# A change to a kernel

A Trainium2 kernel in Tile. Each change is traced through the code before it is run; then its result is given, and at the end why.

## The inputs

From the reference program:

~~~python
kernel_name = 'mk_flamingo_gated_d2_seqx_r4_af06a6'
~~~

The reference program's inputs, by name, type and shape:

~~~text
x: float32 [2, 1024, 256]
ctx_2048: float32 [2, 77, 512]
mask_BxS2_if0: int32 [2, 77]
g_xattn: float32 [2]
g_ffn: float32 [2]
L0_xattn_W_in: float32 [256, 256]
L0_xattn_b_in: float32 [256]
L0_xattn_g_res: float32 [256]
L0_xattn_g_init: float32 [512]
L0_ffn_Wr: float32 [256, 8]
L0_ffn_br: float32 [8]
L0_ffn_W1: float32 [8, 256, 1024]
L0_ffn_b1: float32 [8, 1024]
L0_ffn_W2: float32 [8, 1024, 256]
L0_ffn_b2: float32 [8, 256]
L1_xattn_w_qkv: float32 [768, 256]
L1_xattn_w_proj: float32 [256, 256]
L1_xattn_b_proj: float32 [256]
L1_ffn_gate_w: float32 [32, 256]
L1_ffn_w1: float32 [32, 256, 192]
L1_ffn_w3: float32 [32, 256, 192]
L1_ffn_w2: float32 [32, 192, 256]
L1_ffn_e_bias: float32 [32]
~~~

## The kernel

This version passes the check below. Parts that the changes do not touch are left out, as marked.

~~~python
import math
from contextlib import ExitStack, nullcontext
import numpy as np
import concourse.bacc as bacc
import concourse.bass as bass
import concourse.tile as tile
from concourse import bass_utils, mybir
from concourse.bass import ds
F32 = mybir.dt.float32
F16 = mybir.dt.float16
BF16 = mybir.dt.bfloat16
I32 = mybir.dt.int32
AF = mybir.ActivationFunctionType
ALU = mybir.AluOpType
AX = mybir.AxisListType
PSUM = bass.MemoryType.PSUM
DRAM = bass.MemoryType.DRAM
P = 128
D = 256
S = 1024
# ... lines 21 to 30 left out
XA = 2
G0 = 4
LO0 = tuple(range(16))
STEPS = ((0,0),(0,1),(3,0),(3,1),(3,2),(3,3),(3,4),(3,5))
STAGE = (1, 2, 3, 4, 5, 6, 7, None)
# ... lines 36 to 43 stand in the diff
    for m in least:
        new = best + m
        for t in range(m + 1, cap // P + 1):
            c = (t - 1) * P + 1
            new[c:] = np.maximum(new[c:], best[:tokens + 1 - c] + t)
# ... lines 49 to 51 left out
FIXED0 = [(e, w) for e, n in enumerate(LEAST0) for w in range(n)]
# ... lines 53 to 58 left out
BIG = float(1 << 18)
EPS = 1e-5
NH, HD = 16, 16
NKT = S // P + 1
VW = 17
CLIM = 800.0
# ... lines 65 to 71 stand in the diff
C_H0 = C_E + 32
C_H1 = C_H0 + 4
C_N = C_H1 + 4
Q_WIN, Q_GR, Q_BIN, Q_GI, Q_BR, Q_G4, Q_EB, Q_BP, Q_WR, Q_GW, Q_B1, Q_N = (
    0, 512, 514, 770, 1026, 1034, 1038, 1070, 1326, 1342, 1406, 1470)
def make_consts():
# ... lines 78 to 84 stand in the diff
    dt = -math.log(-math.expm1(logp))
    a = math.exp(-dt)
    b = math.exp(logp)
    q = np.arange(NC2)
    d = q[None, :] - q[:, None]
    with np.errstate(over="ignore", under="ignore"):
        c[:NC2, C_LMT:C_LMT + NC2] = np.where(d >= 0, b * a ** np.maximum(d, 0).astype(np.float64), 0.0)
# ... lines 92 to 94 left out
    for at, e, least, n in ((C_H0, E0, LEAST0, 3), (C_H1, E1, LEAST1, 2)):
# ... lines 96 to 100 left out
def drain(g):
    for _ in g:
        pass
class Chain:
    def __init__(self, gens):
        self.gens = list(gens)
    def add(self, g):
        self.gens.append(g)
    def step(self):
        while self.gens:
            try:
                next(self.gens[0])
                return True
            except StopIteration:
                self.gens.pop(0)
        return False
    def rest(self):
        while self.step():
            pass
class Prog:
    def __init__(self, nc, tc, io, stop=None):
        self.nc, self.tc, self.io, self.stop = nc, tc, io, stop
        self.gather = None
    def rsqrt(self, pool, v, n):
        nc = self.nc
        y = pool.tile([P, n], F32, tag="nr_y", name="nr_y")
        t = pool.tile([P, n], I32, tag="nr_t", name="nr_t")
        a = pool.tile([P, n], F32, tag="nr_a", name="nr_a")
        nc.vector.tensor_scalar(t[:], v.bitcast(I32), 1, None, ALU.logical_shift_right)
        nc.vector.tensor_scalar(y[:].bitcast(I32), t[:], -1.0, float(0x5F3759DF), ALU.mult, ALU.add)
        for _ in range(3):
# ... lines 132 to 135 left out
    def stats(self, pool, xs, mul, add, bufs=None):
        nc = self.nc
        n = len(xs)
        mv = pool.tile([P, n, 2], F32, tag=f"ln_mv{bufs}", name="ln_mv", bufs=bufs)
        v = pool.tile([P, n], F32, tag="ln_v", name="ln_v")
        for i, x in enumerate(xs):
            st = pool.tile([P, 6], F32, tag="ln_st", name="ln_st")
            nc.vector.bn_stats(st[:], x)
            nc.vector.bn_aggr(mv[:, i, :], st[:])
        nc.vector.tensor_scalar(v[:], mv[:, :, 1], mul, add, ALU.mult, ALU.add)
        return mv, self.rsqrt(pool, v[:], n)
    def scale_of(self, pool, tot, n):
        nc = self.nc
        t = pool.tile([P, n], I32, tag="sc_t", name="sc_t")
        u = pool.tile([P, 2, n], I32, tag="sc_u", name="sc_u")
        sv = pool.tile([P, 2, n], I32, tag="sc_s", name="sc_s")
        f = pool.tile([P, n], F32, tag="sc_f", name="sc_f")
        nc.vector.tensor_copy(f[:], tot)
        nc.vector.tensor_scalar(t[:], f[:].bitcast(I32), 23, None, ALU.logical_shift_right)
        nc.vector.tensor_scalar(t[:], t[:], 1.0, None, ALU.add)
        nc.vector.tensor_scalar(t[:], t[:], 1, None, ALU.logical_shift_right)
# ... lines 157 to 160 left out
    def split3(self, pool, dst, src, shape, r=None):
# ... lines 162 to 165 left out
        nc.vector.tensor_tensor(r, src, dst[0], ALU.subtract)
        nc.vector.tensor_copy(dst[1], r)
        nc.vector.tensor_tensor(dst[2], r, dst[1], ALU.subtract)
    def setup(self, cp):
# ... lines 170 to 172 left out
        cst = cp.tile([P, C_N], F32, name="cst")
        par = cp.tile([P, Q_N], F32, name="par")
        self.cst, self.par = cst, par
        self.mi = cp.tile([NC2, 2], I32, name="mi")
        nc.sync.dma_start(self.mi[:], io["mask"])
        nc.sync.dma_start(cst[:], io["cst"])
# ... lines 179 to 181 left out
        self.ident = cst[:, C_ID:C_ID + P]
        self.ones = cst[:, C_ONE:C_ONE + P]
        self.lti = cst[:, C_LTI:C_LTI + P]
        self.pcol = cst[:, C_P:C_P + 1]
        idh = cp.tile([P, P], F16, name="idh")
# ... lines 187 to 193 stand in the diff
        nc.vector.tensor_copy(self.idb[:], self.ident)
        tg = cp.tile([P, 4], F32, name="tg")
        self.tg = tg
    def depool_common(self, cp, wp, pp, big):
        nc, cst, par = self.nc, self.cst, self.par
# ... lines 199 to 205 left out
        pb = pp.tile([NC2, 512], F32, tag="pm", name="pb", bufs=1)
        nc.tensor.matmul(pb[:, 0:2], self.lti[:NC2, :NC2], mf[:], start=True, stop=True)
# ... lines 208 to 210 left out
        nc.vector.tensor_scalar(ng[:], bi[:], 0.0, float(S), ALU.is_lt, ALU.mult)
# ... lines 212 to 216 left out
        bt = big[1][:NC2, 3072:3584].bitcast(F32)
        nc.vector.tensor_scalar(bt, par[:NC2, Q_BIN:Q_BIN + D], tg0[:NC2], None, ALU.mult)
# ... lines 219 to 226 left out
        nc.vector.tensor_scalar(ss[:], ss[:], 1.0 / 512, EPS, ALU.mult, ALU.add)
        r = self.rsqrt(wp, ss[:], 2)
        self.oh, self.dep = [], []
        return dict(cx=cx, bi=bi, io_t=io_t, p1=p1, bt=bt, r=r, big=big[1], r3=big[0][:NC2, 3072:3584].bitcast(F32))
    def depool(self, b, C, cp, wp, pp):
        nc, cst, par = self.nc, self.cst, self.par
# ... lines 233 to 235 left out
        bm = C["big"][:NC2, S:3 * S].bitcast(F32)
        for h in range(2):
            pc = pp.tile([NC2, 512], F32, tag="pth", name="pc", bufs=2)
            nc.tensor.matmul(pc[:], self.on16[:NC2, :NC2], hit[:, 512 * h:512 * h + 512], start=True, stop=True)
            nc.scalar.activation(bm[:, 512 * h:512 * h + 512], pc[:], AF.Sign)
        nc.vector.tensor_tensor_scan(bm, bm, bm, 0.0, ALU.add, ALU.bypass)
        nc.vector.tensor_scalar(bm, bm, 1.0, float(NC2), ALU.max, ALU.min)
        oh = cp.tile([NC2, S], BF16, name=f"oh{b}")
        nc.vector.tensor_scalar(oh[:], bm, C["p1"][:], None, ALU.is_equal)
        self.oh.append(oh)
# ... lines 246 to 248 left out
        pd = pp.tile([NC2, 512], F32, tag="pm", name="pd", bufs=1)
        nc.tensor.matmul(pd[:, :D], cst[:NC2, C_LMT:C_LMT + NC2], hp, start=True, stop=True)
        nc.vector.scalar_tensor_tensor(hp, pd[:, :D], tg0[:NC2], C["bt"], ALU.mult, ALU.add)
        dep = cp.tile([NC2, 3, D], BF16, name=f"dep{b}")
        self.split3(wp, [dep[:, q, :] for q in range(3)], hp, [NC2, D], C["r3"])
        self.dep.append(dep)
    def shift_scale(self, pool, mv, r, n, tag):
        nb = pool.tile([P, n], F32, tag=tag, name=tag, bufs=4)
        self.nc.vector.scalar_tensor_tensor(nb[:], mv[:, :, 0], -1.0, r, ALU.mult, ALU.mult)
        return nb
    def layer0_stats(self, tiles, wp):
        nc = self.nc
        mv, r = self.stats(wp, [self.x[:, i, :] for i in tiles], 1.0 + EPS, EPS * EPS, 4)
# ... lines 262 to 268 left out
        pt = pp.tile([P, 2, P], F32, tag="pt", name="pt", bufs=2)
# ... lines 270 to 273 left out
        py = pp.tile([P, D], F32, tag="py", name="py")
# ... lines 275 to 280 left out
    def router(self, g, R, wp, pp):
        nc, tc = self.nc, self.tc
        E, K = R["E"], R["K"]
        G = R["G"]
        tiles = list(range(G * g, G * g + G))
        mv, r = self.stats(wp, [self.x[:, i, :] for i in tiles], 1.0, EPS)
# ... lines 287 to 337 left out
        w = R["wp"].tile([P, G, E], F32, tag="w", name="w", bufs=NT // G if R["kind"] == "softmax" else 2)
# ... lines 339 to 374 left out
        wk = wp.tile([P, G, 3, K], F32, tag="wk", name="wk")
# ... lines 376 to 426 left out
    def prefill(self, R, zt, e=None):
# ... lines 428 to 441 left out
    def tables(self, R, cp, wp, pp):
        nc, cst = self.nc, self.cst
# ... lines 444 to 499 left out
        sp = wp.tile([P, NS], F32, tag="t_sp", name="t_sp")
# ... lines 501 to 555 left out
    def w0_prep(self, es, W, pp, tag="pw", bufs=1, after=None):
# ... lines 557 to 569 left out
        pt = pp.tile([P, m], F32, tag=tag, name="pt_w2", bufs=bufs)
# ... lines 571 to 604 left out
        self.gather = nc.gpsimd.indirect_dma_start(out=xg[:], out_offset=None, in_=R["xd"][:],
                                     in_offset=bass.IndirectOffsetOnAxis(ap=it[:, 0:1], axis=0))
# ... lines 607 to 621 left out
        pt = pp.tile([P, 4, P], F16, tag="pt", name="pt", bufs=1)
# ... lines 623 to 626 left out
        return dict(xg=xg, w1=w1, xt=xt, r=rs, fixed=fixed)
# ... lines 628 to 654 left out
        c.update(hh=hh, hl=hl, sc=sc, ix=ix)
# ... lines 656 to 661 left out
        py = pp.tile([P, 2, D], F32, tag="py", name="py", bufs=2)
# ... lines 663 to 673 left out
    def y_out(self, j, R, ix, y):
# ... lines 675 to 682 left out
        R["ysc"].append(b)
    def y_early(self, R, b, mine, other):
        if other in R["kinds"]:
            self.tc.declare_no_dep(b.ins, group=R["name"] + other, reason="the first batch's rows are in the first slots")
        self.tc.add_to_no_dep_group(R["name"] + mine, b.ins)
        R["kinds"].add(mine)
        if mine == "early":
            data = mybir.DependencyInfo(mybir.DependencyClass.Sync, mybir.DependencyReason.DATA)
            self.tc.add_manual_dep(b.ins, R["ysc"][R["first"] - 1].ins.name, data)
    def qkv_weights(self, A, cp, sp, pp, tag):
        nc, io = self.nc, self.io
        def stage(name):
            return sp.tile([P, 2048], F32, tag="wst", name=name)
# ... lines 696 to 701 left out
        yield
# ... lines 703 to 706 left out
        nc.vector.tensor_reduce(cn.rearrange("p h b -> p b h"), cs.rearrange("p b (h d) -> p b h d", h=NH), AX.X, ALU.add)
        cm = cx[:, 1568:1584]
        nc.vector.tensor_reduce(cm, cn, AX.X, ALU.max)
        pt = pp.tile([P, 512], F32, tag=tag, name="ct", bufs=1)
        nc.tensor.transpose(pt[:NH, 0:P], cm, self.ident)
        ch = cx[:NH, 1584:1585]
        nc.vector.tensor_reduce(ch, pt[:NH, 0:P], AX.X, ALU.max)
        dg = cx[:NH, 1600:1616]
        nc.vector.tensor_scalar(dg, self.ident[:NH, :NH], ch, None, ALU.mult)
        pt = pp.tile([P, 512], F32, tag=tag, name="cb", bufs=1)
        nc.tensor.matmul(pt[:, 0:NH], self.ones[:NH], dg, start=True, stop=True)
        nc.vector.tensor_copy(A["kb"][:], pt[:, 0:NH])
        yield
# ... lines 720 to 724 left out
        for k in range(2):
            nc.scalar.activation(sq, tv[:, k], AF.Square, accum_out=ss[:, k:k + 1])
            nc.vector.tensor_reduce(hs[:, k, :], sq[:, D:2 * D].rearrange("p (h d) -> p h d", h=NH), AX.X, ALU.add)
        yield
        pt = pp.tile([P, 512], F32, tag=tag, name="pt_q", bufs=1)
        for k in range(2):
            nc.tensor.matmul(pt[:, 0:1], self.ones, ss[:, k:k + 1], start=(k == 0), stop=(k == 1))
        for k in range(2):
            nc.tensor.matmul(pt[:, NH:2 * NH], self.ones, hs[:, k, :], start=(k == 0), stop=(k == 1))
        s, si = self.scale_of(cp, pt[:, 0:1], 1)
        A["inv"] = si
        nc.vector.scalar_tensor_tensor(A["kb"][:], pt[:, NH:2 * NH], 258.0, A["kb"][:], ALU.mult, ALU.max)
        yield
        for k in range(2):
            nc.scalar.activation(w16[:, k, 0, :], tv[:, k], AF.Identity, scale=s)
            nc.vector.scalar_tensor_tensor(w16[:, k, 1, :], tv[:, k], s, w16[:, k, 0, :], ALU.mult, ALU.subtract)
        nc.sync.dma_start(A["wqd"][:], w[:, 0:6 * D].bitcast(F16))
        yield
    def attn_weights(self, A, cp, tp):
        nc, io = self.nc, self.io
        A["w"] = cp.tile([P, 2, 2, 3 * D], F16, name="wqkv16")
        nc.sync.dma_start(A["w"][:].rearrange("p k s n -> p (k s n)"), A["wqd"][:])
        wpj = tp.tile([P, 2, D], F32, name="wproj", bufs=1)
        nc.sync.dma_start(wpj[:], io["w_projT"].rearrange("(k p) n -> p k n", p=P))
# ... lines 749 to 755 stand in the diff
        nc.sync.dma_start(cx[:NC2], self.io["ctx"].rearrange("b p d -> p b d"))
        A["cx"] = cx
        for b in range(2):
            V = cp.tile([P, NKT * NH * VW + 16], F32, name=f"vaug{b}")
            nc.gpsimd.memset(V[:, (NKT - 1) * NH * VW:], 0.0)
            Vv = V[:, 0:NKT * NH * VW].rearrange("p (t h d) -> p t h d", t=NKT, h=NH)
            if b:
                nc.gpsimd.memset(Vv[:, 0:NKT - 1, :, HD:VW], 1.0)
            else:
                nc.sync.dma_start(V[:, 0:(NKT - 1) * NH * VW], A["vd"][:])
# ... lines 766 to 772 stand in the diff
        kt = cp.tile([P, NKT, 4, KW], BF16, name="ksp")
        nc.gpsimd.memset(kt[:, NKT - 1], 0.0)
        nc.gpsimd.memset(kt[:, 0:NKT - 1, :, 96:KR], 1.0)
        nc.gpsimd.memset(kt[:NC2, NKT - 1, :, 96:KR], 1.0)
        A["qsp"], A["ksp"] = qt, kt
    def attn_qkv(self, b, j, mv, r, A, wp, pp, tags, bufs, xp=None):
        nc = self.nc
        x = self.x[:, 8 * b + j, :]
        m = j % mv.shape[1]
        xn = wp.tile([P, D], F32, tag="xna", name="xna", bufs=bufs)
        nc.vector.tensor_scalar(xn[:], x, mv[:, m, 0:1], r[:, m:m + 1], ALU.subtract, ALU.mult)
        xh = wp.tile([P, 2 * D], F16, tag="xha", name="xha", bufs=bufs)
        nc.vector.tensor_copy(xh[:, 0:D], xn[:])
        nc.vector.tensor_tensor(xh[:, D:2 * D], xn[:], xh[:, 0:D], ALU.subtract)
        yield
        pt = pp.tile([P, 4, P], F16, tag=tags[4], name="pt_a", bufs=tags[5])
# ... lines 789 to 792 left out
        yield
# ... lines 794 to 801 left out
        yield
# ... lines 803 to 807 left out
        qe = wp.tile([P, 512], F32, tag="qe", name="qe", bufs=bufs)
        if b:
            vo = A["V"][b][1][:, j, :, 0:HD]
        else:
            vt = wp.tile([P, NH, VW], F32, tag="vt", name="vt", bufs=bufs)
            nc.gpsimd.memset(vt[:, :, HD:VW], 1.0)
            vo = vt[:, :, 0:HD]
        vi = pv[:].rearrange("p (h d) -> p h d", h=NH)
        if b:
            nc.vector.tensor_scalar(qe[:], pq[:], inv, None, ALU.mult)
            nc.vector.tensor_scalar(vo, vi, inv, None, ALU.mult)
        else:
            nc.scalar.activation(qe[:], pq[:], AF.Identity, scale=inv)
            nc.scalar.activation(vo, vi, AF.Identity, scale=inv)
            nc.sync.dma_start(A["vd"][:, j * NH * VW:(j + 1) * NH * VW], vt[:].rearrange("p h d -> p (h d)"))
        sq = wp.tile([P, D], F32, tag="sqa", name="sqa", bufs=1)
        nc.gpsimd.tensor_tensor(sq[:], qe[:, 0:D], qe[:, 0:D], ALU.mult)
        nc.vector.tensor_reduce(A["qn"][b][:, j, :], sq[:].rearrange("p (h d) -> p h d", h=NH), AX.X, ALU.add)
        for s in range(2):
            nc.sync.dma_start(A["qkd"][b].rearrange("g p t s c -> p t s g c")[:, j, s],
                              qe[:, D * s:D * s + D].rearrange("p (g c) -> p g c", g=4))
# ... lines 829 to 851 stand in the diff
        if side == 0:
            sp, dst = A["qsp"], A["qT"][b, hg]
        else:
# ... lines 855 to 863 stand in the diff
            rc = wp.tile([P, 1, 4, HD], F32, tag="src", name="src", bufs=1)
            cs = A["cx"][:NC2, b:b + 1, 64 * hg:64 * hg + 64].rearrange("p t (h d) -> p t h d", h=4)
            parts.append((sp[:NC2, 8:9], cs, rc[:NC2]))
        for v, x, rr in parts:
            nc.vector.tensor_copy(v[:, :, :, 0:16], x)
            nc.vector.tensor_tensor(rr, x, v[:, :, :, 0:16], ALU.subtract)
            nc.vector.tensor_copy(v[:, :, :, 16:32], rr)
            if side == 0:
                nc.vector.tensor_tensor(v[:, :, :, 32:48], rr, v[:, :, :, 16:32], ALU.subtract)
# ... lines 873 to 875 left out
            else:
                nc.vector.tensor_tensor(v[:, :, :, 48:64], rr, v[:, :, :, 16:32], ALU.subtract)
# ... lines 878 to 880 left out
        yield
        if side == 0:
            c = A["cneg"][b][:, :, 4 * hg:4 * hg + 4]
            r1 = wp.tile([P, 8, 4], F32, tag="s3c", name="s3c")
            nc.vector.tensor_copy(sp[:, :, :, 96], c)
            nc.vector.tensor_tensor(r1[:], c, sp[:, :, :, 96], ALU.subtract)
            nc.vector.tensor_copy(sp[:, :, :, 97], r1[:])
            nc.vector.tensor_tensor(sp[:, :, :, 98], r1[:], sp[:, :, :, 97], ALU.subtract)
        for t0 in range(0, n, 2):
            m = min(2, n - t0)
            pt = pp.tile([KR, 2, 4, P], BF16, tag="pa", name="pt_h")
            for t in range(m):
                for h in range(4):
                    nc.tensor.transpose(pt[:, t, h, :], sp[:, t0 + t, h, 0:KR], self.idb[:])
            d = dst[:, :, P * t0:P * (t0 + m)].rearrange("p h (t c) -> p t h c", t=m)
            (nc.scalar.copy if act and (t0 // 2) % 2 else nc.vector.tensor_copy)(d, pt[:, 0:m])
            yield
    def attn_tiles(self, b, hg, side, A, ap):
        if side == 0:
            A["qT"][b, hg] = ap.tile([KR, 4, S], BF16, tag="qT", name="qT", bufs=2)
        else:
            A["kT"][b, hg] = ap.tile([KR, 4, NKT * P], BF16, tag="kT", name="kT", bufs=2)
    def attn_max(self, b, A, ap, wp, pp):
        nc = self.nc
        for side in range(2):
            self.attn_tiles(b, 0, side, A, ap)
        for hg in range(4):
            for side in range(2):
                d = A["kT" if side else "qT"]
                d[b, hg] = d[b, 0]
                for _ in self.attn_split(b, hg, side, A, wp, pp):
                    pass
            qT, kT = A["qT"][b, hg], A["kT"][b, hg]
            for t in range(8):
                mx = wp.tile([P, 4, 2], F32, tag="mx", name="mx")
                pc = pp.tile([P, 4, NC2], F32, tag="pm", name="pc_m", bufs=1)
                for h in range(4):
                    q = qT[0:96, h, P * t:P * t + P]
                    ps = pp.tile([P, 2, 512], F32, tag="ps", name="ps_m")
                    for c in range(2):
                        nc.tensor.matmul(ps[:, c, :], q, kT[0:96, h, 512 * c:512 * c + 512], start=True, stop=True)
                    nc.vector.tensor_reduce(mx[:, h, 0:1], ps[:].rearrange("p a b -> p (a b)"), AX.X, ALU.max)
                    nc.tensor.matmul(pc[:, h, :], q, kT[0:96, h, S:S + NC2], start=True, stop=True)
                nc.vector.tensor_reduce(mx[:, :, 1], pc[:], AX.X, ALU.max)
                m = wp.tile([P, 4], F32, tag="mneg", name="mneg")
                nc.vector.tensor_tensor(m[:], mx[:, :, 0], mx[:, :, 1], ALU.max)
                nc.vector.tensor_scalar(A["cneg"][b][:, t, 4 * hg:4 * hg + 4], m[:], -1.0, None, ALU.mult)
    def attn_heads(self, b, hg, qb, A, wp, pp):
        nc = self.nc
        qT, kT, V = A["qT"][b, hg], A["kT"][b, hg], A["V"][b][0]
# ... lines 931 to 933 left out
        for kt in range(NKT + 1):
            cur = []
            if kt < NKT:
                for pr in range(2):
                    ps = pp.tile([P, 2, 512], F32, tag="ps", name="ps")
                    for u in range(2):
                        h = 2 * pr + u
                        nc.tensor.matmul(ps[:, u, :], kT[:, h, P * kt:P * kt + P], qT[:, h, q0:q0 + 512],
                                         start=True, stop=True)
                    pe = wp.tile([P, 2, 512], F32, tag="pexp", name="pexp", bufs=4)
                    nc.scalar.activation(pe[:], ps[:], AF.Exp)
                    cur.append(pe)
            if prev is not None:
                for u in range(4):
                    v = VW * (NH * (kt - 1) + 4 * hg + u)
                    nc.tensor.matmul(acc[32 * u:32 * u + 32, :], V[:, v:v + 32], prev[u // 2][:, u % 2, :],
                                     start=(kt == 1), stop=(kt == NKT))
            prev = cur
            yield
        ot = wp.tile([P, 512], F32, tag="ot", name="ot")
        nc.vector.tensor_copy(ot[:], acc[:])
        pt = pp.tile([P, 4, 4, 32], F32, tag="pa", name="pt_o")
        for t in range(4):
            nc.tensor.transpose(pt[:, t].rearrange("p h d -> p (h d)"), ot[:, P * t:P * t + P], self.ident)
# ... lines 958 to 960 left out
        nc.vector.tensor_tensor(o[:].rearrange("p t (g h d) -> p t g h d", g=4, h=4)[:, :, hg], pt[:, :, :, 0:HD],
                                rc[:, :, :, None].to_broadcast([P, 4, 4, HD]), ALU.mult)
    def attn_out(self, b, qb, t, A, wp, pp):
# ... lines 964 to 966 left out
        pt = pp.tile([P, 2, P], F32, tag="pa", name="pt_p")
        for k in range(2):
            nc.tensor.transpose(pt[:, k, :], o[:, t, P * k:P * k + P], self.ident)
        oT = wp.tile([P, 2, P], F32, tag="oT", name="oT", bufs=2)
        nc.vector.tensor_copy(oT[:], pt[:])
        py = pp.tile([P, D], F32, tag="pm", name="py_p", bufs=self.R1["tags"][3])
        for k in range(2):
            nc.tensor.matmul(py[:], oT[:, k, :], A["wpj"][:, k, :], start=(k == 0), stop=(k == 1))
        nc.vector.tensor_tensor(x, x, py[:], ALU.add)
        yield
    def attention(self, R0, dp, W1, route, after):
        nc, tc = self.nc, self.tc
        with ExitStack() as so:
            tp = so.enter_context(tc.tile_pool(name="att", bufs=2, side="right", reuse_waits="tile"))
            late = []
            def finish(b, qb, A, pp):
                for t in range(4):
                    yield from self.attn_out(b, qb, t, A, tp, pp)
                if route:
                    yield from route(2 * b + qb, tp, pp)
            with ExitStack() as st:
                pp = st.enter_context(tc.tile_pool(name="atp", bufs=2, space=PSUM, reuse_waits="tile"))
                self.attn_main(st, R0, dp, W1, tp, pp, finish, late)
            after()
            with tc.tile_pool(name="ltp", bufs=4, space=PSUM, reuse_waits="tile") as pp:
                self.R1["tags"] = ("pa", "pm", 4, 4)
                for a in late:
                    drain(finish(*a, pp))
    def attn_main(self, st, R0, dp, W1, tp, pp, finish, late):
        nc, tc = self.nc, self.tc
        ap = st.enter_context(tc.tile_pool(name="at", bufs=1, reuse_waits="tile"))
# ... lines 998 to 1005 stand in the diff
            for j in range(8):
                yield from self.attn_qkv(b, j, mv, r, A, wp, pp, ("pa", "pm", 2, 1, "pa", 2), 2)
                self.add_bp(8 * b + j, A)
        for i in range(8):
            self.add_bp(i, A)
        def split(b, hg, side, act=False):
            self.attn_tiles(b, hg, side, A, ap)
            yield from self.attn_split(b, hg, side, A, wp, pp, act)
# ... lines 1014 to 1028 stand in the diff
                A["o"][b, qb] = (tp if b else wp).tile([P, 4, D], F32, tag="otok", name="otok", bufs=2)
            for hg, qb in ORDER[b]:
                nxt = {(0, 0): (b, 1), (1, 0): (b, 2), (2, 0): (b, 3), (3, 0): (1, 0) if b == 0 else None}.get((hg, qb))
                if nxt == (1, 0):
                    bg.rest()
                    bound(1)
                if nxt:
                    first = Chain([split(*nxt, 1), split(*nxt, 0)])
                for _ in self.attn_heads(b, hg, qb, A, wp, pp):
                    first.step()
                    if (b, hg, qb) == (1, 2, 0):
# ... lines 1040 to 1042 left out
                if qb == 1 or (b, hg, qb) == (1, 2, 0):
                    first.rest()
                A["left"][b, qb] -= 1
                if A["left"][b, qb] == 0:
                    if (b, qb) == (1, 1):
                        late.append((b, qb, A))
# ... lines 1049 to 1052 left out
    def w1_tables(self, W):
# ... lines 1054 to 1056 left out
        def twice(v):
            return v[:, None, :].to_broadcast([P, 2, E1])
# ... lines 1059 to 1062 left out
    def w1_prep(self, e, W, sp, pp):
        nc, io = self.nc, self.io
        wf = sp.tile([P, 2, 2, I1], F32, tag="v_wf", name="v_wf")
        for n, src in enumerate(("w1", "w3")):
            nc.sync.dma_start(wf[:, :, n, :], io[src][e].rearrange("(k p) i -> p k i", p=P))
        w2 = sp.tile([P, 2, D], F32, tag="v_w2", name="v_w2")
# ... lines 1069 to 1071 left out
        yield
        ss = sp.tile([P, 2], F32, tag="v_ss", name="v_ss")
        for n, v in enumerate((wf[:].rearrange("p k n i -> p (k n i)"), w2[:].rearrange("p k d -> p (k d)"))):
            j = sp.tile([P, 768], BF16, tag="v_j", name="v_j", bufs=1)[:, 0:768 - 256 * n]
            nc.vector.scalar_tensor_tensor(j, v, 1.0, v, ALU.mult, ALU.mult, accum_out=ss[:, n:n + 1])
        yield
        pt = pp.tile([P, 2], F32, tag="pa", name="pt_v")
        nc.tensor.matmul(pt[:], self.ones, ss[:], start=True, stop=True)
        tx = sp.tile([P, 2], I32, tag="v_tx", name="v_tx")
        nc.vector.tensor_scalar(tx[:], pt[:].bitcast(I32), 2.0 ** 23, None, ALU.add)
        nc.vector.tensor_scalar(tx[:], tx[:], 24, None, ALU.logical_shift_right)
        sc = W["sc"][:, :, :, e]
        nc.vector.tensor_scalar(sc[:, 0].bitcast(I32), tx[:], -2.0 ** 23, 201.0 * 2 ** 23, ALU.mult, ALU.add)
        nc.vector.tensor_scalar(sc[:, 1].bitcast(I32), tx[:], 2.0 ** 23, 53.0 * 2 ** 23, ALU.mult, ALU.add)
        yield
        wo = sp.tile([P, W1N], F16, tag="v_wo", name="v_wo", bufs=1)
# ... lines 1088 to 1093 left out
        yield
# ... lines 1095 to 1100 left out
        nc, R = self.nc, self.R1
# ... lines 1102 to 1113 left out
        return dict(xg=xg)
# ... lines 1115 to 1117 left out
        pt = pp.tile([P, 4, P], F16, tag="pt", name="pt", bufs=2)
# ... lines 1119 to 1148 left out
        c.update(a=a, sc=sc, ix=ix)
# ... lines 1150 to 1152 left out
        pt = pp.tile([P, 2, 2, P], F16, tag="pa", name="pt_a", bufs=2)
# ... lines 1154 to 1156 left out
        at = wp.tile([P, 2, 2, P], F16, tag="aT", name="aT")
# ... lines 1158 to 1162 left out
        at, r = c["at"], c["r"] + 8 * I1
        wv = W["w"][:, 0:ne, :].rearrange("p e c -> p (e c)")
        py = pp.tile([P, D], F32, tag="py", name="py", bufs=2)
# ... lines 1166 to 1174 left out
    def moe1_weights(self, W):
        nc = self.nc
        mp = W["st"].enter_context(self.tc.tile_pool(name="m1", bufs=1, reuse_waits="tile"))
# ... lines 1178 to 1182 left out
    def moe1(self, R, W):
        nc, tc = self.nc, self.tc
        with ExitStack() as st:
            mp = st.enter_context(tc.tile_pool(name="m1t", bufs=1, side="right", reuse_waits="tile"))
            pp = st.enter_context(tc.tile_pool(name="m1p", bufs=2, space=PSUM, reuse_waits="tile"))
            R["tags"] = ("pt", "py", 2, 2)
            with ExitStack() as s2:
                tp = s2.enter_context(tc.tile_pool(name="tabv", bufs=1, side="right", reuse_waits="tile"))
                R["vals"] = W["vals"] = [tp.tile([P, 2, E1], F32, name=f"v1_{n}") for n in range(3)]
                self.w1_tables(W)
                self.tables(R, mp, s2.enter_context(tc.tile_pool(name="tab1", bufs=1, side="right", reuse_waits="tile")), pp)
            wp = st.enter_context(tc.tile_pool(name="m1w", bufs=2, side="right", reuse_waits="tile"))
            st.enter_context(tc.manual_schedule(engines={mybir.EngineType.SP}))
            def slots(j0, j1):
                ctx = {}
                for t in range(j0, j1 + 5):
# ... lines 1199 to 1208 left out
                    if j0 <= t - 5 < j1:
                        self.slot1_down(t - 5, ctx.pop(t - 5), R, W, wp, pp)
            slots(0, MAIN1)
            self.more(R, MORE1, slots)
        W["st"].close()
        with ExitStack() as st:
            wp = st.enter_context(tc.tile_pool(name="c1w", bufs=NT, reuse_waits="tile"))
            yv = R["y"][0:T * K1, :].rearrange("(i p k) d -> p i k d", p=P, k=K1)
            ov = self.io["out"].rearrange("b (i p) d -> p (b i) d", p=P)
            for i in range(NT):
                yt = wp.tile([P, K1, D], F32, tag="yt", name="yt")
                nc.sync.dma_start(yt[:], yv[:, i])
                nc.vector.tensor_tensor(yt[:, 0:2, :], yt[:, 0:2, :], yt[:, 2:4, :], ALU.add)
                nc.gpsimd.tensor_tensor(yt[:, 0, :], yt[:, 0, :], yt[:, 1, :], ALU.add)
                nc.vector.tensor_tensor(yt[:, 0, :], self.x[:, i, :], yt[:, 0, :], ALU.add)
                nc.scalar.dma_start(ov[:, i, :], yt[:, 0, :])
    def run(self):
        nc, tc, io = self.nc, self.tc, self.io
        with ExitStack() as top:
            cp = top.enter_context(tc.tile_pool(name="cp", bufs=1, reuse_waits="tile"))
            dp = top.enter_context(tc.tile_pool(name="dp", bufs=1, space=DRAM))
            self.setup(cp)
            R1 = dict(name="r1", G=4, E=E1, K=K1, least=LEAST1, passes=C_H1, n=2, first=FIRST1, kinds=set(), NS=NS1, kind="sigmoid", gate=self.tg[:, 3:4], wmul=W1N, npay=7, nxn=2, one=1, act=False, lo=(),
                      tags=("pa", "pm", 2, 1), sc=[], ysc=[], w=[], bias=self.par[:, Q_EB:Q_EB + E1])
            R1["xd"] = dp.tile([(E1 + 1) * REG, row_words(K1)], I32, name="xd1")
            R1["y"] = dp.tile([T * K1 + NS1 * P, D], F32, name="y1")
            self.R1 = R1
# ... lines 1236 to 1244 stand in the diff
                    drain(self.combine0(range(8, NT), R0, wp, "yt", 3))
                self.dump()
                return
            R1["mk"] = R1["wp"] = top.enter_context(tc.tile_pool(name="mk1", bufs=2, reuse_waits="tile"))
            W1["st"] = top.enter_context(ExitStack())
# ... lines 1250 to 1258 left out
    def moe0(self, cp, dp):
        nc, tc, io, cst = self.nc, self.tc, self.io, self.cst
        with ExitStack() as st:
            mp = st.enter_context(tc.tile_pool(name="m0", bufs=1, reuse_waits="tile"))
            R = dict(name="r0", G=G0, E=E0, K=K0, least=LEAST0, passes=C_H0, n=3, first=FIRST0, kinds=set(), NS=NS0, kind="softmax", gate=self.tg[:, 2:3], wmul=1, tags=("pth", "pm", 2, 1), sc=[], ysc=[], w=[], npay=16, nxn=4, act=True, lo=LO0)
            R["xd"] = dp.tile([T, row_words(K0)], I32, name="xd0")
# ... lines 1265 to 1274 left out
            st.enter_context(tc.manual_schedule(engines={mybir.EngineType.SP}))
            with ExitStack() as s2:
# ... lines 1277 to 1285 left out
                C = self.depool_common(w1p, tw, pp, [W[n][:, E0 - 1, :] for n in ("w1", "w")])
# ... lines 1287 to 1298 left out
                nc.vector.tensor_reduce(W["b1sq"][:], bq[:], AX.X, ALU.add)
# ... lines 1300 to 1309 left out
                nc.vector.tensor_scalar(R["noff"][:], cst[:, C_E:C_E + E0], -1.0, BIG, ALU.mult, ALU.add)
                preps = Chain(self.w0_prep(es, W, pp, "pm", 1, lambda: self.xth) for es in PREP)
                def front(g):
                    for i in range(4):
                        self.layer0(4 * g + i, *st0[g], i, wp, pp)
                        yield
# ... lines 1316 to 1320 left out
                zt = tw.tile([P, row_words(K1)], I32, name="zt")
# ... lines 1322 to 1324 left out
                for g in range(NT // G0):
# ... lines 1326 to 1329 left out
                    for n, _ in enumerate(self.router(g, R, wp, pp)):
# ... lines 1331 to 1338 left out
            with ExitStack() as s2:
# ... lines 1340 to 1343 left out
                sp = s3.enter_context(tc.tile_pool(name="m0w", bufs=2, reuse_waits="tile"))
                qkv = Chain([])
                preps = Chain(self.w0_prep((e,), W, pp) for e in range(PREP[-1][-1] + 1, E0))
                def slots(j0, j1):
                    ctx = {}
                    for t in range(j0, j1 + 2):
# ... lines 1350 to 1355 left out
                        if j0 <= t - 2 < j1:
                            self.slot0_down(t - 2, ctx.pop(t - 2), R, W, wp, pp)
                def beside(t):
                    if t == 1:
                        self.w0_load(7, W, sp)
                    for _ in range(LATE.get(t, 0)):
                        preps.step()
                    if t == QT:
                        preps.rest()
                        qkv.add(self.qkv_weights(self.A, cp, sp, pp, "pw"))
                    if t == QS:
# ... lines 1367 to 1369 left out
                    for _ in range(QN if t >= FIRST0 + QD else t <= QS):
# ... lines 1371 to 1374 left out
                qkv.rest()
                self.more(R, MORE0, slots)
        return R
    def first_qkv(self, R, wp, sp, pp):
        nc, A = self.nc, self.A
# ... lines 1380 to 1393 stand in the diff
        nc.tensor.transpose(pw[:E0, :P], R["w"][i // R["G"]][:, i % R["G"], :], self.ident)
        wt = wp.tile([E0, P], F32, tag="wt", name="wt", bufs=1)
        nc.scalar.copy(wt[:], pw[:E0, :P])
        pb2 = pp.tile([P, 512], F32, tag="py", name="pb2")
        nc.tensor.matmul(pb2[:, :D], wt[:], b2[:], start=True, stop=True)
        nc.vector.tensor_tensor(self.x[:, i, :], self.x[:, i, :], pb2[:, :D], ALU.add)
    def combine0(self, tiles, R, wp, tag, bufs, early=False):
        nc = self.nc
        yv = R["y"][0:T * K0, :].rearrange("(i p k) d -> p i k d", p=P, k=K0)
        for i in tiles:
            yt = wp.tile([P, K0, D], F32, tag=tag, name="yt", bufs=bufs)
# ... lines 1405 to 1411 stand in the diff
             w1="L1_ffn_w1", w3="L1_ffn_w3", w2="L1_ffn_w2")
def host_arrays(inputs):
    inp = {k: np.asarray(v) for k, v in inputs.items()}
    a = {k: np.ascontiguousarray(inp[v]) for k, v in NAMES.items()}
    a["mask"] = np.ascontiguousarray(inp["mask_BxS2_if0"].T)
# ... lines 1417 to 1420 left out
    def rows(v):
        return np.broadcast_to(v[None, :], (P, v.shape[0]))
    a["par"] = np.ascontiguousarray(np.concatenate([
        halves(inp["L0_xattn_W_in"].T), inp["L0_xattn_g_res"].reshape(2, P).T, rows(inp["L0_xattn_b_in"]),
        rows(inp["L0_xattn_g_init"][:D]), rows(inp["L0_ffn_br"]), rows(inp["g_xattn"]), rows(inp["g_ffn"]),
        rows(inp["L1_ffn_e_bias"]), rows(inp["L1_xattn_b_proj"]), halves(inp["L0_ffn_Wr"]),
        halves(inp["L1_ffn_gate_w"].T), inp["L0_ffn_b1"].reshape(E0 * 8, P).T], axis=1))
    a["cst"] = make_consts()
    return a
def build(arrays, stop=None):
    nc = bacc.Bacc("TRN2", target_bir_lowering=False, num_devices=1)
    io = {k: nc.dram_tensor(k, v.shape, mybir.dt.from_np(v.dtype), kind="ExternalInput").ap()
          for k, v in arrays.items()}
    io["out"] = nc.dram_tensor("out", (2, S, D), F32, kind="ExternalOutput").ap()
# ... lines 1435 to 1442 left out
~~~

## The check

Each version is built for the chip and then run in the instruction-level simulator with its race detector on. The run must end, and the outputs must be finite and agree with the reference within bounds. A version can fail by a data race, a semaphore race, a deadlock, NaN or inf, wrong values, a read of memory that it has not written, or a refusal by the build. The simulator fills memory that was never written with NaN and refuses most reads of bytes that still belong to an earlier tile. Tile gives a tile its slot at its first write; tiles of one tag take their slots in the order in which the code first writes them, while other ready work may be reordered; a deadlock over slots is found when the kernel is built.

## Change 1, to the kernel above

~~~diff
--- before.py
+++ after.py
@@ -36,8 +36,10 @@
 NORM_ACT = (0, 1)
 LATE = {t: 2 for t in range(17)}
 W1ACT = 99
-QT, QS, QN, QD = 17, 24, 5, 2
+QT, QS, QN, QD = 17, 24, 4, 2
 QTAGS = ("py", "pw", 2, 1, "pw", 1)
+QCUTS, QB = ((0, 2), (2, 4), (4, 6), (6, 8)), 1
+FIRST = (1, 0, 1, 1)
 WAHEAD = 18
 def most_slots(tokens, cap, least):
     best = np.zeros(tokens + 1, np.int64)
@@ -65,7 +67,7 @@
 KR, KW = 99, 100
 ORDER = (((0, 0), (0, 1), (1, 0), (1, 1), (2, 0), (2, 1), (3, 0), (3, 1)),
          ((0, 0), (0, 1), (1, 0), (1, 1), (2, 0), (3, 0), (3, 1), (2, 1)))
-C_ID, C_US, C_ONE, C_LTI, C_LMT = 0, 128, 256, 384, 512
+C_ID, C_ONE, C_LTI, C_LMT = 0, 128, 256, 384
 C_J = C_LMT + NC2
 C_P = C_J + NJ
 C_E = C_P + 1
@@ -78,7 +80,6 @@
     c = np.zeros((P, C_N), np.float32)
     i = np.arange(P)
     c[:, C_ID:C_ID + P] = np.eye(P)
-    c[:, C_US:C_US + P] = i[:, None] < i[None, :]
     c[:, C_ONE:C_ONE + P] = 1.0
     c[:, C_LTI:C_LTI + P] = i[:, None] <= i[None, :]
     logp = -0.001
@@ -187,7 +188,7 @@
         us16 = cp.tile([P, P], F16, name="us16")
         on16 = cp.tile([P, P], F16, name="on16")
         nc.vector.tensor_copy(idh[:], self.ident)
-        nc.vector.tensor_copy(us16[:], cst[:, C_US:C_US + P])
+        nc.vector.tensor_tensor(us16[:], self.lti, self.ident, ALU.subtract)
         nc.vector.memset(on16[:], 1.0)
         self.idh, self.us16, self.on16 = idh, us16, on16
         self.idb = cp.tile([P, P], BF16, name="idb")
@@ -749,7 +750,7 @@
         nc.vector.tensor_scalar(wpj[:], wpj[:], self.tg[:, 1:2], None, ALU.mult)
         bp = tp.tile([P, D], F32, name="bproj", bufs=1)
         nc.vector.tensor_scalar(bp[:], self.par[:, Q_BP:Q_BP + D], self.tg[:, 1:2], None, ALU.mult)
-        A.update(wpj=wpj, bp=bp, V=[], qkh={}, qT={}, kT={}, o={}, cneg=[])
+        A.update(wpj=wpj, bp=bp)
     def attn_setup(self, A, cp):
         nc = self.nc
         cx = cp.tile([P, 2, 2 * D], F32, name="cx1")
@@ -766,7 +767,6 @@
             nc.gpsimd.memset(Vv[:NC2, NKT - 1, :, HD:VW], 1.0)
             nc.vector.tensor_copy(Vv[:NC2, NKT - 1, :, 0:HD], cx[:NC2, b, D:2 * D].rearrange("p (h d) -> p h d", h=NH))
             A["V"].append((V, Vv))
-            A["cneg"].append(cp.tile([P, 8, NH], F32, name=f"cneg{b}"))
             if b:
                 A["qn"].append(cp.tile([P, 8, NH], F32, name=f"qn{b}"))
         qt = cp.tile([P, 8, 4, KW], BF16, name="qsp")
@@ -829,23 +829,27 @@
         yield
     def add_bp(self, i, A):
         self.nc.gpsimd.tensor_tensor(self.x[:, i, :], self.x[:, i, :], A["bp"][:], ALU.add)
-    def attn_bound(self, b, A, wp, pp):
-        nc = self.nc
-        a = wp.tile([P, 8, NH], F32, tag="ba", name="ba", bufs=1)
-        t = wp.tile([P, 8, NH], I32, tag="bt", name="bt", bufs=1)
-        nc.vector.tensor_tensor(a[:], A["qn"][b][:], A["kb"][:, None, :].to_broadcast([P, 8, NH]), ALU.mult)
-        nc.vector.tensor_scalar(t[:], a[:].bitcast(I32), 1, None, ALU.logical_shift_right)
-        nc.vector.tensor_scalar(t[:], t[:], 1.0, float(0x1FBD1DF5), ALU.mult, ALU.add)
-        nc.vector.tensor_scalar(A["cneg"][b][:], t[:].bitcast(F32), -1.05, None, ALU.mult)
-        m = wp.tile([P, 1], F32, tag="bm", name="bm", bufs=1)
-        nc.vector.tensor_reduce(m[:], a[:].rearrange("p a b -> p (a b)"), AX.X, ALU.max)
-        pt = pp.tile([1, P], F32, tag="pa", name="pt_b")
-        nc.tensor.transpose(pt[:], m[:], self.ident)
-        f = wp.tile([1, 1], F32, tag="bf", name="bf", bufs=1)
-        nc.vector.tensor_reduce(f[:], pt[:], AX.X, ALU.max)
-        fl = wp.tile([1, 1], I32, tag="bfl", name="bfl", bufs=2)
-        nc.vector.tensor_scalar(fl[:], f[:], CLIM, None, ALU.is_gt)
+    def attn_bound(self, b, A, wp, pp, tag, out):
+        nc = self.nc
+        cneg, fl = out
+        a = wp.tile([P, D], F32, tag="sqa", name="ba", bufs=1)[:, 0:8 * NH].rearrange("p (a b) -> p a b", a=8)
+        t = wp.tile([P, D], F32, tag="xna", name="bt")[:, 0:8 * NH].rearrange("p (a b) -> p a b", a=8).bitcast(I32)
+        nc.vector.tensor_tensor(a, A["qn"][b][:], A["kb"][:, None, :].to_broadcast([P, 8, NH]), ALU.mult)
+        nc.vector.tensor_scalar(t, a.bitcast(I32), 1, None, ALU.logical_shift_right)
+        nc.vector.tensor_scalar(t, t, 1.0, float(0x1FBD1DF5), ALU.mult, ALU.add)
+        nc.vector.tensor_scalar(cneg[:], t.bitcast(F32), -1.05, None, ALU.mult)
+        m = wp.tile([P, 512], F32, tag="qe", name="bm")
+        nc.vector.tensor_reduce(m[:, 0:1], a.rearrange("p a b -> p (a b)"), AX.X, ALU.max)
+        pt = pp.tile([P, 256], F32, tag=tag, name="pt_b", bufs=1)
+        nc.tensor.transpose(pt[:1, 0:P], m[:, 0:1], self.ident)
+        nc.vector.tensor_reduce(m[:1, 1:2], pt[:1, 0:P], AX.X, ALU.max)
+        nc.vector.tensor_scalar(fl[:], m[:1, 1:2], CLIM, None, ALU.is_gt)
+        A["cneg"].append(cneg)
         return fl
+    def attn_load(self, b, hg, A, wp):
+        t = wp.tile([P, 8, 2, 64], F32, tag="qkh", name="qkh")
+        self.nc.sync.dma_start(t[:], A["qkd"][b, hg])
+        A["qkh"][b, hg] = t
     def attn_split(self, b, hg, side, A, wp, pp, act=False):
         nc = self.nc
         n = 8 + side
@@ -855,9 +859,7 @@
             sp, dst = A["ksp"], A["kT"][b, hg]
         r = wp.tile([P, 8, 4, HD], F32, tag="sr", name="sr", bufs=1)
         if (b, hg) not in A["qkh"]:
-            t = wp.tile([P, 8, 2, 64], F32, tag="qkh", name="qkh")
-            nc.sync.dma_start(t[:], A["qkd"][b, hg])
-            A["qkh"][b, hg] = t
+            self.attn_load(b, hg, A, wp)
         src = A["qkh"][b, hg][:, :, side, :].rearrange("p t (h d) -> p t h d", h=4)
         parts = [(sp[:, 0:8], src, r[:])]
         if side:
@@ -998,8 +1000,9 @@
         A = self.A
         wp = st.enter_context(tc.tile_pool(name="atw", bufs=2, reuse_waits="tile"))
         v1 = st.enter_context(tc.tile_pool(name="v1", bufs=2, reuse_waits="tile"))
+        self.attn_load(0, 0, A, wp)
+        self.attn_setup(A, ap)
         self.attn_weights(A, ap, tp)
-        self.attn_setup(A, ap)
         self.moe1_setup(tp)
         def proj(b):
             mv, r = self.stats(wp, [self.x[:, 8 * b + j, :] for j in range(8)], 1.0, EPS)
@@ -1014,15 +1017,21 @@
         prep = Chain(self.w1_prep(e, W1, v1, pp) for e in range(E1))
         bg = Chain([self.combine0(range(8, NT), R0, wp, "qkh", 2), proj(1)])
         def bound(b):
-            fl = self.attn_bound(b, A, wp, pp)
+            if b:
+                fl = self.attn_bound(1, A, wp, pp, "pm", (ap.tile([P, 8, NH], F32, name="cneg1"), ap.tile([1, 1], I32, name="flag1")))
+            else:
+                fl = A["flag"]
             with tc.If(nc.values_load(fl[0:1, 0:1], min_val=0, max_val=1) > 0):
                 qkh = A["qkh"]
                 A["qkh"] = {}
                 self.attn_max(b, A, ap, wp, pp)
                 A["qkh"] = qkh
         bound(0)
-        drain(split(0, 0, 1, True))
-        drain(split(0, 0, 0, True))
+        ks, qs = split(0, 0, 1, True), split(0, 0, 0, True)
+        for g in FIRST:
+            next((ks, qs)[g], None)
+        drain(ks)
+        drain(qs)
         A["left"] = {(b, qb): 4 for b in range(2) for qb in range(2)}
         for b in range(2):
             for qb in range(2):
@@ -1236,9 +1245,10 @@
             W1 = dict(wd=dp.tile([P * E1, W1N], F16, name="w1wd"))
             W1["sc"] = cp.tile([P, 2, 2, E1], F32, name="w1sc")
             self.W1 = W1
-            self.A = dict(kb=cp.tile([P, NH], F32, name="kb"), qn=[cp.tile([P, 8, NH], F32, name="qn0")],
+            self.A = dict(kb=cp.tile([P, NH], F32, name="kb"), cneg=[], V=[], qkh={}, qT={}, kT={}, o={}, qn=[cp.tile([P, 8, NH], F32, name="qn0")],
                           wqd=dp.tile([P, 12 * D], F16, name="wqd"), vd=dp.tile([P, 8 * NH * VW], F32, name="vd"),
                           qkd=dp.tile([2, 4, P, 8, 2, 64], F32, name="qkd"))
+            self.bound0 = cp.tile([P, 8, NH], F32, name="cneg0"), cp.tile([1, 1], I32, name="flag0")
             R0 = self.moe0(cp, dp)
             if self.stop == "x2":
                 with tc.tile_pool(name="c0w", bufs=1, reuse_waits="tile") as wp:
@@ -1380,14 +1390,20 @@
         A["w"] = wp.tile([P, 2, 2, 3 * D], F16, name="wqkv0")
         nc.sync.dma_start(A["w"][:].rearrange("p k s n -> p (k s n)"), A["wqd"][:])
         yield
-        st = []
-        for h in range(2):
-            for _ in self.combine0(range(4 * h, 4 * h + 4), R, wp, "yt0", 2, True):
-                pass
-            st.append(self.stats(sp, [self.x[:, 4 * h + j, :] for j in range(4)], 1.0, EPS, 2))
+        st = {}
+        def rows(tiles):
+            drain(self.combine0(tiles, R, wp, "yt0", 2, True))
+            mv, r = self.stats(sp, [self.x[:, i, :] for i in tiles], 1.0, EPS, 2)
+            for n, i in enumerate(tiles):
+                st[i] = mv[:, n:n + 1, :], r[:, n:n + 1]
+        cuts = QCUTS
+        rows(range(*cuts[0]))
         for j in range(8):
-            mv, r = st[j // 4]
-            yield from self.attn_qkv(0, j, mv, r, A, wp, pp, QTAGS, 1, sp)
+            for c in cuts[1:]:
+                if c[0] == j + QB:
+                    rows(range(*c))
+            yield from self.attn_qkv(0, j, *st.pop(j), A, wp, pp, QTAGS, 1, sp)
+        A["flag"] = self.attn_bound(0, A, wp, pp, QTAGS[1], self.bound0)
     def b2_term(self, i, R, b2, wp, pp):
         nc = self.nc
         pw = pp.tile([P, 512], F32, tag="py", name="pw")
@@ -1405,7 +1421,8 @@
             load = nc.sync.dma_start(yt[:], yv[:, i])
             if early:
                 self.y_early(R, load, "early", "late")
-            nc.gpsimd.tensor_tensor(yt[:, 0, :], yt[:, 0, :], yt[:, 1, :], ALU.add)
+            with self.tc.issue_after(self.gather.ins) if early else nullcontext():
+                nc.gpsimd.tensor_tensor(yt[:, 0, :], yt[:, 0, :], yt[:, 1, :], ALU.add)
             nc.vector.tensor_tensor(self.x[:, i, :], self.x[:, i, :], yt[:, 0, :], ALU.add)
             yield
 NAMES = dict(x="x", ctx="ctx_2048", W1="L0_ffn_W1", W2="L0_ffn_W2", b2="L0_ffn_b2",
~~~

### Trace

1. Diff, in order.
 - QN goes from 5 to 4; QCUTS, QB and FIRST are new.
 - C_US leaves the constants, and C_ONE, C_LTI and C_LMT move down by 128 columns.
 - us16 is computed from lti and ident.
 - attn_weights no longer initialises V, qkh, qT, kT, o and cneg; attn_setup no longer allocates cneg.
 - attn_bound reuses tags "sqa", "xna" and "qe", takes a PSUM tag, and writes the (cneg, fl) pair passed in.
 - attn_load is split out of attn_split.
 - attn_main loads qkh (0,0) first and runs attn_setup before attn_weights. bound(0) reads a ready flag, and the first two splits interleave by FIRST.
 - run() holds the dictionary entries and allocates cneg0 and flag0 in cp.
 - first_qkv combines rows in pairs and ends with the bound of batch 0.
 - combine0 puts the early gpsimd add behind the last gather.

2. Constants. After the change ident is columns 0..127, ones 128..255, lti 256..383, and LMT starts at 384. Every later offset derives from C_LMT, and C_N shrinks by 128. `c[:, C_US...]` is deleted together with its only printed reader. lti is i<=j and ident is i==j, so the difference is i<j with values 0 and 1, exact in F16. Both operands are SBUF tensors starting at partition 0, assigned above the subtract. The values match the old ones.

3. Dictionary moves. attn_setup does `A["V"].append`, now before attn_weights. Does "V" exist? run() builds self.A with cneg=[], V=[], qkh={}, qT={}, kT={}, o={}, before moe0. The `A.update(wpj=wpj, bp=bp)` in attn_weights no longer wipes them, so the (0,0) entry from attn_load and the cneg appended in moe0 survive. attn_setup reads ctx, vd and A["qn"], none of them made by attn_weights. A["w"] is replaced before proj(1) runs.

4. Row cuts. rows(0,1) runs before j=0. At j=1, c[0]==2 matches, giving rows 2,3. At j=3 rows 4,5; at j=5 rows 6,7; at j=7 nothing matches. Each st[j] exists before `st.pop(j)`: j=2 was filled at j=1, and j=7 at j=5. In attn_qkv, `m = j % mv.shape[1]` with mv[:, n:n+1, :] gives m=0, and r[:, 0:1] of the one-column slice is the right column.

5. Could the statistics run out of slots? ln_mv has bufs=2. Before j=1, pairs (0,1) and (2,3) are live. Before j=3, (0,1) is finished, so (4,5) takes its slot. Before j=5, (2,3) is finished. At most two are live, as with the two old halves, which were both live at j=0. The rsqrt result follows the same count.

6. Early reads of y. These loads now come later, interleaved with more scatters. y_early waives the dependency between an early load and the group "late", and adds a Sync edge to `R["ysc"][R["first"] - 1]`. That entry exists, since the steps sit after the first slots. The early rows are tiles 0..7, batch 0, as before. The waiver is two-way through "kinds", so trace position does not alter which pairs are exempt. The late side's call is left out. Earlier scatters write the same y tile that the loads read.

7. issue_after. The gather is a gpsimd instruction already traced, and the add is on gpsimd too. Can this close a cycle? The edge points backward in trace order. The gather waits for its index table and an xg slot, both released by earlier slot work; neither needs this add. The SP loads of yt0 (2 bufs) wait for adds of earlier tiles. All edges point backward. nullcontext is imported.

8. attn_bound body. a is 128 F32 columns of a [P,256] tile, and t is the same size viewed as I32; each view splits 8x16. qn[0] is full because all eight attn_qkv are traced first, and kb was finished by qkv_weights. The transpose reads m[:,0:1], written by the reduce, and puts 1x128 in pt[:1,0:128]. The reduce then writes m[:1,1:2], which fl reads. No unwritten column is read. Vector reads PSUM legally, and the transpose is F32 into F32.

9. PSUM tags. QTAGS[1] is "pw" with one buffer, and attn_bound asks bufs=1; 256 F32 is 1 KiB, inside one bank. At bound(1) the tag is "pm" with bufs=1, matching pc_m and py_p (R1 tags[3] = 1). "xna" and "qe" take the pool default. In atw that is 2 and equals proj's bufs. In first_qkv the pool's constructor is left out, so its default cannot be compared with 1.

10. Space. cp gains cneg0 (8*16*4 = 512 bytes) plus a padded flag and loses 512 bytes of cst. The at pool loses cneg0, and atw loses its four small bound tags and the flag's. Growth is negligible.

11. qkh across the If. The tile (0,0) is now written before `tc.If` and read after it, while attn_max loads four qkh tiles with 2 bufs. Does the third tile wait for a release that lies after the If? Slots come from a free pool: the outer tile keeps slot 0 and hg=0 takes slot 1. Both its splits are traced before hg=1 loads, so slot 1 is released for hg=1, then 2 and 3. One slot suffices. `A["qkh"] = qkh` restores the outer entry, whose bytes were not reused. This would fail only under strict rotation.

12. Interleaved splits. FIRST steps qs, ks, qs, qs. qs's first step makes qT, fills qsp and yields; its "sr" residual (bufs=1) has no printed read after that yield. ks then takes "sr", fills ksp and makes kT. The second qs step reads cneg[0], present from moe0, writes columns 96..98 of qsp and transposes. qsp and ksp are separate, "pa" tiles are evacuated before each yield, and the drains finish both.

13. bound(1). cneg1 and flag1 are allocated and written there, and appended as index 1. bg.rest() has filled qn[1] first, and split(1,0) is built afterwards, so cneg[1] exists before use. The flag for b=0 lives in cp, so it outlasts moe0's pools. QN=4 takes fewer steps at a time, and `qkv.rest()` runs before more() and before attention.

14. Weighing. No certain fault appears. The riskiest new access is the qkh tile held over the If; the free slot cycling inside attn_max, one hg finished before the next load, closes it. Next is the default bufs of the unseen first_qkv pool, then the early loads, closed by the Sync edge to ysc[first-1]. The forecast is a pass.

Verdict before the run: it passes the check (chance of passing: 80 in 100).

### Result

The version deadlocked.

~~~text
DeadlockException: Deadlock detected!
Tile qkh_7900 (needed by I-7896, BassTileConditionalBlock from kernel.py::1024) is waiting for a slot of tag 'qkh' (without tag= or offset=, a tile's tag is its name) of pool 'atw' (bufs=2); only 1 of that tag's slots is held (by qkh_7839), but this control-flow block can't start until as many are free as its body uses.
Tile v_wf_9730 (needed by I-9731, InstDMACopy from kernel.py::1076) is waiting for a slot of tag 'v_wf' (without tag= or offset=, a tile's tag is its name) of pool 'v1' (bufs=2); all of that tag's slots are held by v_wf_9352, v_wf_9514.
Tile v_w2_9733 (needed by I-9734, InstDMACopy from kernel.py::1078) is waiting for a slot of tag 'v_w2' (without tag= or offset=, a tile's tag is its name) of pool 'v1' (bufs=2); all of that tag's slots are held by v_w2_9355, v_w2_9517.
Tile wk_15398 (needed by I-15399, InstIota from kernel.py::377) is waiting for a slot of tag 'wk' (without tag= or offset=, a tile's tag is its name) of pool 'att' (bufs=2); all of that tag's slots are held by wk_13243, wk_13890.
If the tiles on a line above must be live at the same time, raise bufs= for their tag or give some of them another tag.
  line 1458, in kernel: res = bass_utils.run_bass_kernel_spmd(build(arrays), [arrays], core_ids=[0])
  line 1452, in build: with tile.TileContext(nc, schedule_with_timeline_sim=True) as tc:
~~~

## Trying a fix

Block I-7896 cannot start: its body uses more slots of tag "qkh" than are free. Pool atw has 2, and qkh_7839 holds one. The change set this off with `self.attn_load(0, 0, A, wp)` ahead of bound(0); that tile is read only by the splits after the If. Inside, `A["qkh"]` is emptied and attn_max loads four tiles of the same tag, whose two slots must be free before the block starts. The splits wait behind the block, and the block waits for them. Step 11 allowed cycling through one slot, but the reservation precedes the block. The v1 and att lines are likely consequences. A repair can keep the early load and feed the body from other slots. "pexp" has four of the same 4096 bytes per partition and no tile live at bound(0).

~~~diff
--- before.py
+++ after.py
@@ -847,6 +847,6 @@
         A["cneg"].append(cneg)
         return fl
-    def attn_load(self, b, hg, A, wp):
-        t = wp.tile([P, 8, 2, 64], F32, tag="qkh", name="qkh")
+    def attn_load(self, b, hg, A, wp, tag="qkh", bufs=2):
+        t = wp.tile([P, 8, 2, 64], F32, tag=tag, name="qkh", bufs=bufs)
         self.nc.sync.dma_start(t[:], A["qkd"][b, hg])
         A["qkh"][b, hg] = t
@@ -908,4 +908,5 @@
             self.attn_tiles(b, 0, side, A, ap)
         for hg in range(4):
+            self.attn_load(b, hg, A, wp, "pexp", 4)
             for side in range(2):
                 d = A["kT" if side else "qT"]
~~~

The body then needs no slot of "qkh", so the early tile can stay held across the block. At bound(0) all four "pexp" slots are free; at bound(1) their earlier users are finished attn_heads calls, traced before it. The tile size and the count of 4 match the existing tag, so no space is added. The remaining risk is a second fault hidden by this deadlock, in the early row loads or the reordered setup, which keeps the chance moderate. Chance of passing: 80 in 100.

The patched version passed the check.

The run confirms that the build finds a start for the block and that the outputs pass; the patched version was not run on a chip. The patch cures the fault for the check and keeps the early load. The cost falls on the If, which now waits for free "pexp" slots at `bound(1)` too. A third "qkh" slot might be another place to mend, at 4096 bytes more per partition and with the `2` given to `combine0` raised as well. The body loads four tiles of the tag, and nothing printed shows whether it would then use two slots or all three; no run tried it.

## Why change 1 failed

The message states the rule: a control-flow block starts only when as many slots of a tag are free as its body uses, since an If is scheduled as one unit. Before change 1 the load of (0,0) stood in `attn_split`, which was first called for the outer splits after `bound(0)`, so no outer `qkh` tile was held when the block had to start.

On a chip. The build stops while the instructions are being ordered, so no program exists and nothing reaches a chip.

The trace in hindsight. Step 11 stood at the right place and asked the right question, then closed it wrongly: "One slot suffices", and "This would fail only under strict rotation". It treated the If body as ordinary code that takes slots one at a time from what is left. The printed code had the count: two slots, four loads in `attn_max` once `A["qkh"] = {}` has run, and one tile written before the If and read only after it.

Step 14 took over step 11's closure, so the riskiest access was named and passed.

To carry over. When a tile is written before a control-flow block such as a `tc.If` and read only after it, count the slots of that tag that the block's body uses and require that many free while the tile is held. Reuse of slots inside the body did not lower that need to one here.
